# A change to a kernel

A Trainium2 kernel in raw Bass. Each change is traced through the code before it is run; then its result is given, and at the end why.

## The inputs

From the reference program:

~~~python
kernel_name = 'mk_decoder_postln_d1_seqx_r4_68b6b9'
~~~

The reference program's inputs, by name, type and shape:

~~~text
x: float32 [16, 112, 256]
ctx_1024: float32 [16, 375, 256]
L0_attn_ln0_w: float32 [256]
L0_attn_ln0_b: float32 [256]
L0_attn_ln1_w: float32 [4, 256]
L0_attn_ln1_b: float32 [4, 256]
L0_attn_ln2_w: float32 [4, 256]
L0_attn_ln2_b: float32 [4, 256]
L0_attn_time_decay: float32 [4, 256]
L0_attn_time_first: float32 [4, 256]
L0_attn_tmk: float32 [4, 256]
L0_attn_tmv: float32 [4, 256]
L0_attn_tmr: float32 [4, 256]
L0_attn_Wk: float32 [4, 256, 256]
L0_attn_Wv: float32 [4, 256, 256]
L0_attn_Wr: float32 [4, 256, 256]
L0_attn_Wo: float32 [4, 256, 256]
L0_attn_cmk: float32 [4, 256]
L0_attn_cmr: float32 [4, 256]
L0_attn_Wck: float32 [4, 1024, 256]
L0_attn_Wcv: float32 [4, 256, 1024]
L0_attn_Wcr: float32 [4, 256, 256]
L0_xattn_Wq: float32 [256, 256]
L0_xattn_bq: float32 [256]
L0_xattn_Wk: float32 [256, 256]
L0_xattn_bk: float32 [256]
L0_xattn_Wv: float32 [256, 256]
L0_xattn_bv: float32 [256]
L0_xattn_Wp: float32 [256, 256]
L0_xattn_bp: float32 [256]
L0_ffn_w_router: float32 [256, 8]
L0_ffn_w_gating: float32 [256, 8]
L0_ffn_w_gate: float32 [8, 256, 1024]
L0_ffn_w_up: float32 [8, 256, 1024]
L0_ffn_w_down: float32 [8, 1024, 256]
~~~

## The kernel

This version passes the check below. Parts that the changes do not touch are left out, as marked.

~~~python
from contextlib import ExitStack
import concourse.bass as bass
from concourse import mybir
from concourse.alu_op_type import AluOpType as ALU
FP32 = mybir.dt.float32
F32R = mybir.dt.float32r
ACT = mybir.ActivationFunctionType
AX = mybir.AxisListType
P = 128
B, T, C = 16, 112, 256
L, F = 4, 1024
CB = C // P
G = 4
GROUPS = B // G
# ... lines 15 to 21 left out
FT = F // P
NAMES = ["ln1w", "ln1b", "tmk", "tmv", "tmr", "td", "u", "ln2w", "ln2b", "cmk", "cmr", "w", "pmk", "pmr"]
PRM = {n: i for i, n in enumerate(NAMES)}
NPRM, NPRM_IN = len(NAMES), NAMES.index("w")
S = 375
STILES = 3
ST = S // STILES
CG = 2
H, D = 16, 16
E = 8
FB = F // P // 2
WH = 2 * CB * FB * P + FB * C
GATE_TEMP = 0.1
N = B * T
TILES = N // P
COLS = 512
GATE, UP, DOWN = 0, CB * FB * P, 2 * CB * FB * P
def part(w, j):
    return w[:, j * UP:(j + 1) * UP]
def route(pe, out, g, tiles):
    for i, k in enumerate(tiles):
        for b in range(CB):
            ins = pe.matmul(out[:, i * 2 * E:(i + 1) * 2 * E], g["x2t"][:, b, k * P:(k + 1) * P], g["wrt"][:, b, :],
                            start=b == 0, stop=b == CB - 1)
    ins.then_inc(g["r_done"], 1)
def logits_out(act, out, g, tiles):
    act.activation(g["logit"][:, :, tiles.start:tiles.stop, :].rearrange("p w k e -> p k w e"),
                   out[:, 0:len(tiles) * 2 * E].rearrange("p (k w e) -> p k w e", w=2, e=E), ACT.Copy)\
        .then_inc(g["logit_ready"], 1)
EARLY = range((GROUPS - 1) * G * T // P)
LATE = range(EARLY.stop, TILES)
def load_half(engine, raw, io, e, h, loaded):
    f = slice(h * FB * P, (h + 1) * FB * P)
    for j, name in enumerate(("w_gate", "w_up")):
        w = io[name].rearrange("e (b p) f -> p e b f", p=P)
        engine.dma_start(raw[:, j * CB * FB * P:(j + 1) * CB * FB * P].rearrange("p (b f) -> p b f", b=CB),
                         w[:, e, :, f]).then_inc(loaded, 16)
    w = io["w_down"].rearrange("e (f p) c -> p e f c", p=P)
    engine.dma_start(raw[:, 2 * CB * FB * P:WH].rearrange("p (f c) -> p f c", f=FB),
                     w[:, e, h * FB:(h + 1) * FB, :]).then_inc(loaded, 16)
def load_context(engine, io, ct, ct_in, j):
    engine.dma_start(ct[j % 2], io["ctx_t"][:, :, j * CG * S:(j + 1) * CG * S]).then_inc(ct_in[j % 2], 16)
def rwkv_phase(nc, g, io, ctx):
    tiles = ExitStack()
    with tiles:
        def sb(name, shape, dt=FP32):
            return tiles.enter_context(nc.sbuf_tensor(name, shape, dt))
        def sem(name):
            return ctx.enter_context(nc.semaphore(name))
        x = g["x"]
        ident = g["ident"]
# ... lines 73 to 78 left out
        st = {k: sb(f"st{k}", [T, G // 2, 6]) for k in (0, 1, 2)}
        moments = {k: st[k][:].rearrange("p i (e n) -> p (i e) n", n=3) for k in (0, 1, 2)}
# ... lines 81 to 86 left out
        shift = {k: sb(f"shift{k}", [T, G]) for k in (0, 1, 2)}
# ... lines 88 to 91 left out
        with nc.sbuf_tensor("mix_ck", [P, CB, G, T], FP32) as t:
            mixed["ck"] = t
        ckl = sb("ckl", [P, CB, G * T], F32R)
        with nc.sbuf_tensor("kf", [P, FT, G * T], FP32) as t:
# ... lines 96 to 111 left out
        diff = dk
        rw = [sb(f"rw{i}", [P, CB, G, T]) for i in range(2)]
        eu = sb("eu", [P, CB, G, T])
        e1b, e2b = sb("e1b", [P, CB, G, T1]), sb("e2b", [P, CB, G, T1])
        lnden, rec = e2b[:, :, :, 1:T1], e1b[:, :, :, 1:T1]
        aa = sb("aa", [P, CB, G, T1])
# ... lines 118 to 124 stand in the diff
                                          for n in ("stage_in", "whi_ready", "wlo_ready"))
        const_set = sem("const_set")
        lnstat = {k: sem(f"lnstat{k}") for k in (0, 1, 2)}
        lnlog = {k: sem(f"lnlog{k}") for k in (0, 1, 2)}
        lny0 = {k: sem(f"lny0{k}") for k in (0, 1, 2)}
# ... lines 130 to 150 left out
        def gpsimd(pool):
# ... lines 152 to 157 left out
            pool.memset(ident[:], 0.0).then_inc(const_set, 1)
            pool.wait_ge(const_set, 10)
            pool.memset(reset[:, :, 0:1], 2 * NEVER).then_inc(const_set, 1)
            pool.affine_select(out=ident[:], in_=ident[:], compare_op=ALU.not_equal, fill=1.0, base=0,
                               pattern=[[-1, P]], channel_multiplier=1).then_inc(const_set, 1)
        def sync(sp):
            xv = io["x"].rearrange("b t c -> t b c")
            def load_x(c):
                sp.dma_start(x[:, c * G:(c + 1) * G, :], xv[:, c * G:(c + 1) * G, :]).then_inc(x_in[c], 16)
            load_x(0)
            sp.dma_start(ln0w[:], io["ln0_w"].partition_broadcast(T)).then_inc(params_in, 16)
            sp.dma_start(ln0b[:], io["ln0_b"].partition_broadcast(T)).then_inc(params_in, 16)
            sp.dma_start(prm[:, :, :, 0:NPRM_IN], io["prm"]).then_inc(params_in, 16)
# ... lines 171 to 173 left out
            def load_stage(l, name):
# ... lines 175 to 177 left out
                sp.dma_start(stage[name], io["w_" + name][l].rearrange("p b c -> p (b c)")).then_inc(stage_in[name], 16)
            for l in range(STEPS // GROUPS):
# ... lines 180 to 184 left out
                for n, tile, used, per in uses:
                    if l:
                        sp.wait_ge(used, per * GROUPS * l)
                    w = io["w_" + n][l].rearrange("p b c -> p (b c)")
# ... lines 189 to 194 left out
            sp.dma_start(g["wkv"][:], io["wkv"]).then_inc(g["wkv_in"], 16)
            load_context(sp, io, g["ct"], g["ct_in"], 0)
        def vector(dve):
            attention_begins, attention = g["attention"]["vector"](dve)
            steps = [0]
            def did(ins):
                ins.then_inc(dve_step, 1)
                steps[0] += 1
                return steps[0]
            def after(n):
                dve.wait_ge(dve_step, n)
# ... lines 206 to 210 left out
            def stats(k, xc):
                for i in range(G // 2):
                    dve.bn_stats(st[k][:, i, :], xc[:, 2 * i:2 * i + 2, :].rearrange("p g c -> p c g"))\
                        .then_inc(lnstat[k], 1)
            def rsqrt(k, m):
                dve.wait_ge(lny0[k], m + 1)
                after(did(dve.tensor_tensor(yy[k][:], y0[k][:], y0[k][:], ALU.mult)))
                after(did(dve.scalar_tensor_tensor(yy[k][:], m2[k], C * EPS, yy[k][:], ALU.add, ALU.mult)))
                after(did(dve.scalar_tensor_tensor(rstd[k][:], yy[k][:], -3.0 * C, y0[k][:], ALU.add, ALU.mult)))
            def normalise(k, xc):
                for i in range(G):
                    n = did(dve.tensor_scalar(xc[:, i, :], xc[:, i, :], mean[k][:, i:i + 1], rstd[k][:, i:i + 1],
                                              ALU.subtract, ALU.mult))
                return n
            def set_shift(k):
                dve.scalar_tensor_tensor(shift[k][:], mean[k], -1.0, rstd[k][:], ALU.mult, ALU.mult)\
                    .then_inc(shift_ready[k], 1)
            def scale_and_bias(m):
                xc = chunk(m)
                n = did(dve.scalar_tensor_tensor(xc, xc, UNIT, ln0w[:].unsqueeze(1).broadcast_to([T, G, C]),
                                                 ALU.mult, ALU.mult))
                after(n)
                after(did(dve.tensor_tensor(xc, xc, ln0b[:].unsqueeze(1).broadcast_to([T, G, C]), ALU.add)))
            def input_stats(m):
                dve.wait_ge(x_in[m], 16)
# ... lines 236 to 247 left out
            def mix1(m):
                after(difference(m))
                for name, mu in zip(("k", "v", "r"), ("tmk", "tmv", "tmr")):
                    for b in range(CB):
                        dve.scalar_tensor_tensor(mixed[name][:, b], diff[:, b], param(m, b, mu),
                                                 h[1][:, b, :, 0:T], ALU.mult, ALU.add).then_inc(mix1_ready, 1)
            def mix2(m, i, name, mu):
                for b in range(CB):
                    dve.wait_ge(past_ready, 2 * CB * m + CB * i + b + 1)
                    dve.scalar_tensor_tensor(mixed[name][:, b], h[2][:, b, :, 1:T1], param(m, b, mu),
                                             mixed[name][:, b], ALU.mult, ALU.add).then_inc(mix2_ready, 1)
# ... lines 259 to 264 left out
            def wkv_arguments(m):
                n = 0
                if m % GROUPS == 0:
                    for b in range(CB):
                        n = did(dve.tensor_scalar(decay[:, b], reset[:], param(m, b, "w"), None, ALU.add))
                    after(n)
                dve.wait_ge(k_out, m + 1)
                n = did(dve.tensor_tensor_scan(flat(pp), flat(decay), flat(kp), 0.0, ALU.add, ALU.max))
# ... lines 273 to 276 left out
                for b in range(CB):
                    dve.scalar_tensor_tensor(du[:, b], kp[:, b, :, 1:T1], param(m, b, "u"),
                                             pp[:, b, :, 0:T], ALU.add, ALU.subtract).then_inc(arg_ready, 1)
# ... lines 280 to 286 left out
            def wkv_denominator(m):
                dve.wait_ge(exp_ready, 4 * m + 4)
                dve.tensor_tensor(tokens(dp), tokens(eu), at(bb, 0), ALU.add).then_inc(den_ready, 1)
# ... lines 290 to 294 left out
            def wkv_gated(m):
# ... lines 296 to 298 left out
                dve.scalar_tensor_tensor(du[:], th[:], 1.0, du[:], ALU.add, ALU.mult).then_inc(num_ready, 1)
# ... lines 300 to 310 left out
            def add_wkv(m):
                xc = chunk(m)
# ... lines 313 to 328 left out
            def gate_channel(m):
                for i in range(2):
# ... lines 331 to 334 left out
                    dve.scalar_tensor_tensor(cth[:, g2], cth[:, g2], 1.0,
                                             pair[3][0:T, i].rearrange("p (g c) -> p g c", c=C),
                                             ALU.add, ALU.mult).then_inc(cq_done, 1)
            def add_channel(m):
                xc = chunk(m)
# ... lines 340 to 446 left out
        def scalar(act):
# ... lines 448 to 452 left out
            def rsqrt0(k, m):
                act.wait_ge(lnstat[k], G // 2 * (m + 1))
                act.activation(lnv[k][:], m2[k], ACT.Ln, bias=eps[0:T, :], scale=1.0 / C).then_inc(lnlog[k], 1)
                act.wait_ge(lnlog[k], m + 1)
                act.activation(y0[k][:], lnv[k][:], ACT.Exp, scale=-0.5).then_inc(lny0[k], 1)
            def norm_out(k, m, banks, w, b_):
                for b in range(CB):
                    act.wait_ge(turned[k], CB * m + b + 1)
                    act.activation(h[k][:, b, :, 1:T1], padded(banks[:, b, 0:G * T]), ACT.Identity,
                                   bias=param(m, b, b_), scale=param(m, b, w)).then_inc(h_ready[k], 1)
# ... lines 463 to 469 left out
            def normalise(k, m):
                act.wait_ge(shift_ready[k], m + 1 if k else m)
                xc = x[:, (m % GROUPS) * G:(m % GROUPS + 1) * G, :]
# ... lines 473 to 499 left out
            def wkv_exp(m, what):
# ... lines 501 to 507 left out
                else:
                    act.activation(eu[:], rw[m % 2][:], ACT.Relu, bias=most[:], scale=-1.0).then_inc(side_ready, 1)
                    act.wait_ge(side_ready, m + 1)
                    act.activation(eu[:], eu[:], ACT.Exp, bias=most[:], scale=-1.0).then_inc(exp_ready, 1)
# ... lines 512 to 615 left out
        def tensor(pe):
# ... lines 617 to 633 left out
            def tokens_out(banks, src, w, ready, count, waits):
                for i in range(G):
                    for b in range(CB):
                        if i == 0 and b < waits:
                            pe.wait_ge(ready, count + b + 1)
                        ins = pe.matmul(banks[0:T, i // 2, (i % 2) * C:(i % 2 + 1) * C], src[:, b, i, :], w[:, b, :],
                                        start=b == 0, stop=b == CB - 1)
                return ins
# ... lines 642 to 667 left out
            for s in range(-3, STEPS + 1):
                m = s
                if valid(m):
# ... lines 671 to 675 left out
                    tokens_out(pair[0], rw[m % 2], wo, wkv_ready, m, 1).then_inc(wo_done, 1)
# ... lines 677 to 706 left out
                if valid(m):
# ... lines 708 to 710 left out
                    tokens_out(pair[3], mixed["cr"], wcr, mix2_ready, 4 * m, CB).then_inc(cr_done, 1)
# ... lines 712 to 725 left out
def attention_phase(nc, g, io, ctx):
    tiles = ExitStack()
    with tiles:
        def sb(name, shape, dt=FP32):
            return tiles.enter_context(nc.sbuf_tensor(name, shape, dt))
        def sem(name):
            return ctx.enter_context(nc.semaphore(name))
        x, ident = g["x"], g["ident"]
# ... lines 734 to 738 left out
        bias = sb("bias", [P, 3, C], F32R)
# ... lines 740 to 742 left out
        ct = g["ct"] + [sb("ct1", [P, CB, CG * S])[:]]
# ... lines 744 to 752 left out
        st = {i: sb(f"ast{i}", [T, G // 2, 6]) for i in (1, 2)}
        moments = {i: st[i][:].rearrange("p i (e n) -> p (i e) n", n=3) for i in (1, 2)}
        mean = {i: moments[i][:, :, 1] for i in (1, 2)}
        m2 = {i: moments[i][:, :, 2] for i in (1, 2)}
        lnv, y0, yy, rstd, shift = ({i: sb(f"{n}{i}", [T, G]) for i in (1, 2)}
                                    for n in ("alnv", "ay0", "ayy", "arstd", "ashift"))
        xt = sb("xt", [P, CB, G * T])
        qtop, qtotal, qrec, drec = (sb(n, [T, G * H]) for n in ("qtop", "qtotal", "qrec", "drec"))
        qt = [sb(f"qt{i}", [P, CB, G * T]) for i in range(2)]
        ot = xt
        qbanks = tiles.enter_context(nc.psum_tensor("qbanks", [P, 2, 512], FP32))
        proj = tiles.enter_context(nc.psum_tensor("proj", [P, 2 * STILES, C], FP32))
        kvp = tiles.enter_context(nc.psum_tensor("kvp", [P, 512], FP32))
        abanks = tiles.enter_context(nc.psum_tensor("abanks", [P, 2, 512], FP32))
# ... lines 767 to 773 left out
        cth_ready, ctl_ready = sem("acth_ready"), sem("actl_ready")
# ... lines 775 to 786 left out
        pj_done, x2_added, x2_ready = sem("pj_done"), sem("x2_added"), sem("x2_ready")
# ... lines 788 to 811 left out
        def sync(sp):
            xv = io["x"].rearrange("b t c -> t b c")
# ... lines 814 to 817 left out
            for j, name in enumerate(("bk", "bq", "bp")):
                sp.dma_start(rows[0:2, j, :], io[name].partition_broadcast(2)).then_inc(rows_in, 16)
            sp.dma_start(bv[:], io["bv"]).then_inc(bv_in, 16)
            for tile, name in ((wq, "wq"), (wp, "wp")):
                sp.dma_start(tile[:], io[name]).then_inc(w_in, 16)
            load_context(sp, io, ct, ct_in, 1)
# ... lines 824 to 826 left out
            sp.dma_start(g["wrt"][:], io["wrt"]).then_inc(g["wrt_in"], 16)
            load_half(sp, g["raw"][0], io, 0, 0, g["raw_in"][0])
            for j in range(2, B // CG):
                sp.wait_ge(ctl_ready, CG * (j - 1))
                load_context(sp, io, ct, ct_in, j)
                if j * CG % G == 0 and j * CG // G >= 2:
# ... lines 833 to 845 stand in the diff
                ins.then_inc(dve_step, 1)
                steps[0] += 1
                return steps[0]
            def after(n):
                dve.wait_ge(dve_step, n)
            def chunk(c):
                return x[:, c * G:(c + 1) * G, :]
            def tiles(banks):
                return banks[0:T].rearrange("p i (g c) -> p (i g) c", c=C)
# ... lines 855 to 858 left out
            def spread(t):
                return t[:].unsqueeze(2).broadcast_to([t.shape[0], t.shape[1], D])
            def split_rows(j, n):
# ... lines 862 to 864 left out
                n2 = did(dve.tensor_scalar(rowm[:, r], rowh[:, r], ident[:, 0:1], None, ALU.mult))
                after(max(n1, n2))
                dve.scalar_tensor_tensor(bias[:, r], rowl[:, r], ident[:, 1:2], rowm[:, r], ALU.mult, ALU.add)\
                    .then_inc(bias_ready, 1)
            def output_bias():
                dve.wait_ge(pbias_done, 1)
                after(did(dve.tensor_tensor(rows[0:2, 2, :], kvp[0:2, 0:C], rows[0:2, 2, :], ALU.add)))
                split_rows(2, 1)
            def block_diagonals(s):
                ps = kvp[:, 0:CB * (P + 1)].rearrange("p (b n) -> p b n", b=CB)
# ... lines 875 to 878 left out
                dve.tensor_tensor(kvbd[:, o], ps[:, :, 0:P], mask[:].unsqueeze(1).broadcast_to([P, CB, P]), ALU.mult)\
                    .then_inc(bd_ready, 1)
                dve.tensor_tensor(kcm[:, o], ps[:, :, P:P + 1].broadcast_to([P, CB, P // D]),
                                  mask[:, 0:P:D].unsqueeze(1).broadcast_to([P, CB, P // D]), ALU.mult)\
                    .then_inc(bd_ready, 1)
            def low_context(s):
                c0 = (s % CG) * S
# ... lines 886 to 888 left out
                dve.tensor_tensor(ctl[s % 2][:, :, 0:S], ct[s // CG % 2][:, :, c0:c0 + S], cth[s % 2][:, :, 0:S],
                                  ALU.subtract).then_inc(ctl_ready, 1)
            def k_arguments(s):
                ks = k[s % 2][:]
                ps = heads(proj[0:ST, 0:STILES, :])
                dve.wait_ge(proj_done, s + 1)
                dve.wait_ge(v2_ready, s + 1)
                after(did(dve.tensor_reduce(top[:], ps, AX.X, ALU.max)))
                if s >= 2:
                    dve.wait_ge(kv_done, s - 1)
                dve.tensor_tensor(heads(ks), ps, spread(top), ALU.subtract).then_inc(arg_ready, 1)
            def k_normalise(s):
                ks = k[s % 2][:]
                dve.wait_ge(exp_ready, s + 1)
                after(did(dve.tensor_reduce(total[:], heads(ks), AX.X, ALU.add)))
                after(did(dve.reciprocal(rec[:], total[:])))
                dve.tensor_tensor(heads(ks), heads(ks), spread(rec), ALU.mult).then_inc(k_ready, 1)
            def stats(i, c):
                xc = chunk(c)
                for j in range(G // 2):
                    dve.bn_stats(st[i][:, j, :], xc[:, 2 * j:2 * j + 2, :].rearrange("p g c -> p c g"))\
                        .then_inc(lnstat[i], 1)
            def rsqrt(i, c):
                dve.wait_ge(lny0[i], c + 1)
                after(did(dve.tensor_tensor(yy[i][:], y0[i][:], y0[i][:], ALU.mult)))
                after(did(dve.scalar_tensor_tensor(yy[i][:], m2[i], C * EPS, yy[i][:], ALU.add, ALU.mult)))
                after(did(dve.tensor_scalar(yy[i][:], yy[i][:], UNIT, 1.5, ALU.mult, ALU.add)))
                after(did(dve.tensor_tensor(rstd[i][:], yy[i][:], y0[i][:], ALU.mult)))
                dve.scalar_tensor_tensor(shift[i][:], mean[i], -1.0, rstd[i][:], ALU.mult, ALU.mult)\
                    .then_inc(shift_ready[i], 1)
            def add_input(c):
                dve.wait_ge(xin_in[c % 2], 16 * (c // 2 + 1))
                dve.tensor_tensor(chunk(c), chunk(c), xin[c % 2][:], ALU.add).then_inc(sum_done, 1)
# ... lines 922 to 930 left out
            def q_normalise(c):
                qc = q[c % 2][:]
                dve.wait_ge(qexp_ready, c + 1)
                after(did(dve.tensor_reduce(qtotal[:], heads(qc), AX.X, ALU.add)))
# ... lines 935 to 939 left out
            def attend(c):
# ... lines 941 to 944 left out
                dve.tensor_tensor(qc, qc, num[:], ALU.add).then_inc(o_ready, 1)
            def add_attention(c):
                dve.wait_ge(pj_done, c + 1)
                dve.tensor_tensor(chunk(c), chunk(c), tiles(abanks), ALU.add).then_inc(x2_added, 1)
                dve.wait_ge(x2_added, c + 1)
                stats(2, c)
            def low_x2(c):
                cols = slice(c * G * T, (c + 1) * G * T)
                dve.wait_ge(g["xh_ready"], c + 1)
                dve.tensor_tensor(g["xl"][:, :, cols], g["x2t"][:, :, cols], g["xh"][:, :, cols], ALU.subtract)\
                    .then_inc(g["xl_ready"], 1)
            def low_weights(j):
                dve.wait_ge(g["wh_ready"], j + 1)
                dve.tensor_tensor(part(g["wl"][0], j), part(g["raw"][0], j), part(g["wh"][0], j), ALU.subtract)\
# ... lines 959 to 968 left out
            def groups():
                times_up, low_h, combine_arguments, combine_weights, experts = g["expert"]["vector"](dve)
                dve.wait_ge(mask_set, 3)
                for n in range(B):
# ... lines 973 to 985 left out
                    if n + 2 < B:
# ... lines 987 to 1001 left out
                last = GROUPS - 1
# ... lines 1003 to 1027 left out
        def scalar(act):
# ... lines 1029 to 1036 left out
            def rsqrt0(i, c):
                act.wait_ge(lnstat[i], G // 2 * (c + 1))
                act.activation(lnv[i][:], m2[i], ACT.Ln, bias=eps[0:T, :], scale=1.0 / C).then_inc(lnlog[i], 1)
# ... lines 1040 to 1051 left out
            def high_x2(c):
                cols = slice(c * G * T, (c + 1) * G * T)
                act.wait_ge(g["x2t_ready"], c + 1)
                act.activation(g["xh"][:, :, cols], g["x2t"][:, :, cols], ACT.Copy).then_inc(g["xh_ready"], 1)
            def high_weights(j):
                if j == 0:
                    act.wait_ge(g["raw_in"][0], 48)
                act.activation(part(g["wh"][0], j), part(g["raw"][0], j), ACT.Copy).then_inc(g["wh_ready"], 1)
            def high_context(s):
# ... lines 1061 to 1066 left out
                act.activation(cth[s % 2][:, :, 0:S], ct[s // CG % 2][:, :, c0:c0 + S], ACT.Copy).then_inc(cth_ready, 1)
# ... lines 1068 to 1073 left out
            def groups():
                silu, high_h, combine_exp, experts = g["expert"]["scalar"](act)
                last = GROUPS - 1
# ... lines 1077 to 1084 left out
                for n in range(B - 1):
# ... lines 1086 to 1105 left out
                    if i == 0 and c1 is not None:
                        normalise(1, c1, x1_ready)
                        act.wait_ge(x1_turned, CB * (c1 + 1))
                        act.activation(xt[:], qbanks[:, :, 0:G * T], ACT.Copy).then_inc(xt_ready, 1)
# ... lines 1110 to 1113 left out
                act.wait_ge(arg_ready, B)
                act.activation(k[(B - 1) % 2][:], k[(B - 1) % 2][:], ACT.Exp).then_inc(exp_ready, 1)
# ... lines 1116 to 1147 left out
        def tensor(pe):
            def add_bias(out, j, tokens):
                return pe.matmul(out, onesr[:, 0:tokens], bias[:, j, :], start=False, stop=True)
            def project(s):
# ... lines 1152 to 1159 left out
                pe.wait_ge(ctl_ready, s + 1)
# ... lines 1161 to 1177 left out
            def turn(banks, src, done):
                for b in range(CB):
                    for i in range(G):
                        ins = pe.transpose(banks[:, b, i * T:(i + 1) * T], src[:, i, b * P:(b + 1) * P], ident[0:T, 0:T])
                    ins.then_inc(done, 1)
            def tokens_out(banks, src, w, j, done):
                for i in range(G):
                    out = banks[0:T, i // 2, (i % 2) * C:(i % 2 + 1) * C]
                    for b in range(CB):
                        pe.matmul(out, src[:, b, i * T:(i + 1) * T], w[:, b, :], start=b == 0, stop=False)
                    ins = add_bias(out, j, T)
                ins.then_inc(done, 1)
# ... lines 1190 to 1199 left out
            def turn_x2(c):
# ... lines 1201 to 1206 left out
                pe.wait_ge(x2_ready, c + 1)
# ... lines 1208 to 1217 left out
            def project_out(c):
                pe.wait_ge(ot_ready, c + 1)
                pe.wait_ge(bias_ready, 2)
                tokens_out(abanks, ot, wp, 2, pj_done)
# ... lines 1222 to 1234 left out
            last = GROUPS - 1
# ... lines 1236 to 1242 left out
            for n in range(B):
                i, c1, c2 = stage(n)
                if i == 1 and c1 is not None:
                    pe.wait_ge(xt_ready, c1 + 1)
                    tokens_out(qbanks, xt, wq, 1, q_done)
# ... lines 1248 to 1256 left out
                if n + 1 < B:
# ... lines 1258 to 1260 left out
                if n == B - 1:
# ... lines 1262 to 1273 left out
            turn_x2(last - 1)
            attend(last)
            gate_up(0, 0, 2)
            turn_out(last)
            gate_up(0, 0, 3)
            project_out(last)
# ... lines 1280 to 1282 left out
            pe.wait_ge(g["x2t_ready"], last)
            pe.wait_ge(den_read, GROUPS)
            route(pe, kvp, g, EARLY)
            turn_x2(last)
# ... lines 1287 to 1292 left out
        return {"gpsimd": gpsimd, "sync": sync, "vector": vector, "scalar": scalar, "tensor": tensor}
def expert_phase(nc, g, io, ctx):
    tiles_ = ExitStack()
    with tiles_:
        def sb(name, shape, dt=FP32):
# ... lines 1298 to 1306 stand in the diff
        sb("gap_w", [P, 8])
        wh, wl = g["wh"] + [sb("wh1", [P, WH], F32R)], g["wl"] + [sb("wl1", [P, WH], F32R)]
        sil = [sb(f"sil{i}", [P, COLS]) for i in range(2)]
        hf = [sb(f"hf{i}", [P, COLS]) for i in range(2)]
# ... lines 1311 to 1321 stand in the diff
        gu_done, sil_ready, hf_ready, hh_ready, hl_ready = (sem(n) for n in (
            "gu_done", "sil_ready", "hf_ready", "hh_ready", "hl_ready"))
        down_done, acc_done = sem("down_done"), sem("acc_done")
        lnstat, lnlog, lny0, shift_ready, out_ready, out_stored = (sem(n) for n in (
            "flnstat", "flnlog", "flny0", "fshift_ready", "out_ready", "out_stored"))
# ... lines 1327 to 1334 stand in the diff
        def columns(c):
# ... lines 1336 to 1345 stand in the diff
        def following(e, h):
            return (e, 1) if h == 0 else (e + 1, 0)
        def is_first(e):
            return isinstance(e, int) and e == 0
        def rounds(e):
            return range(AHEAD if is_first(e) else 0, STEPS_E)
        def banks(e, t, f):
            if is_first(e) and t < AHEAD:
                n = 2 * (t * FB + f)
                return bank[4 - n % 3], bank[4 - (n + 1) % 3]
            return bank[2 * (f % 2)], bank[2 * (f % 2) + 1]
        def split_here(e, t, f):
            if isinstance(e, int) and e == E - 1 and t > GROUPS:
                return None
            if is_first(e) and t < GROUPS:
                return SPLITS_0.get((t, f))
            return t % GROUPS - 1 if f == 1 and t % GROUPS else None
        def experts(engine, body):
            body(0)
            with engine.Fori(1, E - 1) as e:
                body(e)
            body(E - 1)
        def gpsimd(pool):
# ... lines 1369 to 1386 stand in the diff
            def did(ins):
                ins.then_inc(dve_step, 1)
                steps[0] += 1
                return steps[0]
            def after(n):
# ... lines 1392 to 1398 stand in the diff
                dve.wait_ge(logit_ready, 2)
                after(did(dve.tensor_scalar(logit[:, 1], logit[:, 1], 1.0 / GATE_TEMP, None, ALU.mult)))
                after(did(dve.tensor_reduce(top[:], lf, AX.X, ALU.max)))
                dve.tensor_tensor(lf, lf, top[:].unsqueeze(2).broadcast_to([P, 2 * TILES, E]), ALU.subtract)\
                    .then_inc(larg_ready, 1)
            def combine_weights():
                ct = cw[:].rearrange("p e k -> p k e")
                dve.wait_ge(lexp_ready, 1)
                after(did(dve.tensor_reduce(total[:], lf, AX.X, ALU.add)))
                after(did(dve.reciprocal(rec[:], total[:])))
                after(did(dve.tensor_tensor(lf, lf, rec[:].unsqueeze(2).broadcast_to([P, 2 * TILES, E]), ALU.mult)))
                after(did(dve.tensor_tensor(ct, logit[:, 0], logit[:, 1], ALU.mult)))
                after(did(dve.tensor_reduce(cws[:], ct, AX.X, ALU.add)))
                after(did(dve.tensor_scalar(cws[:], cws[:], 1e-9, None, ALU.add)))
# ... lines 1413 to 1419 stand in the diff
                dve.wait_ge(sil_ready, e * HID_E + n + 1)
                dve.wait_ge(gu_done, e * (2 * HID_E) + 2 * n + 2)
                reached(dve, hh_ready, e * HID_E + n - 1)
                reached(dve, hl_ready, e * HID_E + n - 1)
                dve.tensor_tensor(hf[i][:, 0:w], sil[i][:, 0:w], banks(e, t, f)[1][:, 0:w], ALU.mult).then_inc(hf_ready, 1)
            def low_h(e, n):
                t, f = n // FB, n % FB
                w = columns(t % GROUPS).stop - columns(t % GROUPS).start
# ... lines 1428 to 1447 stand in the diff
                        times_up(e, t, f)
                        low_h(e, t * FB + f - 1)
                        j = split_here(e, t, f)
# ... lines 1451 to 1468 stand in the diff
                    if i < k.stop - 1:
                        did(last)
                last.then_inc(lnstat, 1)
            def final_scale(c):
                k = slice(tiles(c).start, tiles(c).stop)
                dve.wait_ge(lny0, c + 1)
                after(did(dve.tensor_tensor(yy[:, k], y0[:, k], y0[:, k], ALU.mult)))
                after(did(dve.scalar_tensor_tensor(yy[:, k], mv[:, k, 1], EPS, yy[:, k], ALU.add, ALU.mult)))
                after(did(dve.tensor_scalar(yy[:, k], yy[:, k], -0.5, 1.5, ALU.mult, ALU.add)))
                after(did(dve.tensor_tensor(rstd[:, k], yy[:, k], y0[:, k], ALU.mult)))
                dve.scalar_tensor_tensor(shift[:, k], mv[:, k, 0], -1.0, rstd[:, k], ALU.mult, ALU.mult)\
                    .then_inc(shift_ready, 1)
# ... lines 1481 to 1491 stand in the diff
                final_scale(3)
            return times_up, low_h, combine_arguments, combine_weights, all_experts
        def scalar(act):
# ... lines 1495 to 1507 stand in the diff
                w = columns(t % GROUPS).stop - columns(t % GROUPS).start
                n = t * FB + f
                act.wait_ge(gu_done, e * (2 * HID_E) + 2 * n + 1)
                reached(act, hf_ready, e * HID_E + n - 1)
                act.activation(sil[f % 2][:, 0:w], banks(e, t, f)[0][:, 0:w], ACT.Silu).then_inc(sil_ready, 1)
            def expert(e):
                for t in rounds(e):
                    for f in range(FB):
                        silu(e, t, f)
                        high_h(e, t * FB + f - 1)
# ... lines 1518 to 1521 left out
            def combine_exp():
                act.wait_ge(larg_ready, 1)
                lf = logit[:].rearrange("p w k e -> p (w k e)")
                act.activation(lf, lf, ACT.Exp).then_inc(lexp_ready, 1)
            def rsqrt0(c):
                k = slice(tiles(c).start, tiles(c).stop)
                act.wait_ge(lnstat, c + 1)
                act.activation(lnv[:, k], mv[:, k, 1], ACT.Ln, bias=eps[:]).then_inc(lnlog, 1)
                act.wait_ge(lnlog, c + 1)
                act.activation(y0[:, k], lnv[:, k], ACT.Exp, scale=-0.5).then_inc(lny0, 1)
# ... lines 1532 to 1538 stand in the diff
                experts(act, expert)
                high_h(E - 1, HID_E - 1)
                act.wait_ge(eps_set, 1)
                act.preload_act_table_set(LN_EXP)
                rsqrt0(0)
                rsqrt0(1)
# ... lines 1545 to 1549 left out
        def tensor(pe):
            def gate_up(e, t, f):
                h, c = t // GROUPS, t % GROUPS
                w = columns(c).stop - columns(c).start
                ahead = is_first(e) and t < AHEAD
                n = t * FB + f
                if f == c == 0:
                    pe.wait_ge(wl_ready, e * SPLIT_E + 3 * h + 3)
                if f == h == 0 and is_first(e):
                    pe.wait_ge(xl_ready, -(-columns(c).stop // (G * T)))
                if ahead and n == 0:
                    pe.wait_ge(g["v01_ready"], B)
                reached(pe, hf_ready, e * HID_E + n - 1)
                for k, w0 in ((0, GATE), (1, UP)):
                    if ahead and k:
                        if n:
                            pe.wait_ge(sil_ready, n)
                        else:
                            pe.wait_ge(g["karg_ready"], B)
                    i = 0
                    for a, m in ((xh, wh), (xl, wh), (xh, wl)):
                        for b in range(CB):
                            o = w0 + b * FB * P + f * P
                            ins = pe.matmul(banks(e, t, f)[k][:, 0:w], m[h][:, o:o + P], a[:, b, columns(c)],
                                            start=i == 0, stop=i == 3 * CB - 1)
# ... lines 1575 to 1608 stand in the diff
    with ExitStack() as ctx:
        g = {
            "x": ctx.enter_context(nc.sbuf_tensor("x", [T, B, C], FP32)),
            "ident": ctx.enter_context(nc.sbuf_tensor("ident", [P, P], FP32)),
            "raw": [ctx.enter_context(nc.sbuf_tensor(f"raw{i}", [P, WH], FP32)) for i in range(2)],
# ... lines 1614 to 1620 stand in the diff
        g["stage"] = {"ck": g["raw"][0][:, 0:CB * F], "cv": g["raw"][1][:, 0:CB * F]}
        cols = CB * CG * S
        g["ct"] = [g["raw"][1][:, 0:cols].rearrange("p (b n) -> p b n", b=CB)]
        g["wkv"] = g["raw"][1][:, cols:cols + CB * 2 * C].rearrange("p (b n) -> p b n", b=CB)
        phases = ExitStack()
# ... lines 1626 to 1633 stand in the diff
        expert = g["expert"] = expert_phase(nc, g, io, phases)
        with phases:
            block = phases.enter_context(nc.Block())
            @block.gpsimd
            def _(pool):
                rwkv["gpsimd"](pool)
# ... lines 1640 to 1656 left out
def lay_out(inputs):
# ... lines 1658 to 1668 left out
    out["ctx_t"] = np.ascontiguousarray(a["ctx_1024"].reshape(B * S, CB, P).transpose(2, 1, 0))
# ... lines 1670 to 1677 left out
    return out
def kernel(**inputs):
    import concourse.bacc as bacc
    from concourse.bass_utils import run_bass_kernel_spmd
    nc = bacc.Bacc("TRN2", target_bir_lowering=False, num_devices=1)
# ... lines 1683 to 1689 stand in the diff
    return r.results[0]["out_x"]
~~~

## The check

Each version is built for the chip and then run in the instruction-level simulator with its race detector on. The run must end, and the outputs must be finite and agree with the reference within bounds. A version can fail by a data race, a semaphore race, a deadlock, NaN or inf, wrong values, a read of memory that it has not written, or a refusal by the build. The simulator fills memory that was never written with NaN and refuses most reads of bytes that still belong to an earlier tile.

## Change 1, to the kernel above

~~~diff
--- before.py
+++ after.py
@@ -118,7 +118,7 @@
         bb = sb("bb", [P, CB, G, T1])
         pair = [tiles.enter_context(nc.psum_tensor(f"pair{i}", [P, 2, 512], FP32)) for i in range(4)]
         params_in = sem("params_in")
-        x_in = [sem(f"x_in{c}") for c in range(GROUPS)]
+        x_in = g["group_in"] = [sem(f"group_in{c}") for c in range(GROUPS)]
         wexp_done, w_ready = sem("wexp_done"), sem("w_ready")
         w_in = {n: sem("w_in_" + n) for n in ("k", "v", "r", "o", "cr")}
         stage_in, whi_ready, wlo_ready = ({w: sem(f"{n}_{w}") for w in ("ck", "cv")}
@@ -833,13 +833,8 @@
                     c = j * CG // G
                     sp.wait_ge(sum_done, c - 1)
                     load_x(c)
-            for c in range(GROUPS):
-                if c == 2:
-                    sp.wait_ge(ctl_ready, B - CG)
-                    load_half(sp, g["raw"][1], io, 0, 1, g["raw_in"][1])
-                sp.wait_ge(x2_ready, c + 1)
-                sp.dma_start(io["x2"].rearrange("(s t) c -> t s c", t=T)[:, c * G:(c + 1) * G, :],
-                             x[:, c * G:(c + 1) * G, :]).then_inc(g["x2_kept"], 16)
+            sp.wait_ge(ctl_ready, B - CG)
+            load_half(sp, g["raw"][1], io, 0, 1, g["raw_in"][1])
         def vector(dve):
             steps = [0]
             def did(ins):
@@ -1298,9 +1293,9 @@
             return tiles_.enter_context(nc.sbuf_tensor(name, shape, dt))
         def sem(name):
             return ctx.enter_context(nc.semaphore(name))
-        x, ident, raw, raw_in, x2_kept = g["x"], g["ident"], g["raw"], g["raw_in"], g["x2_kept"]
+        ident, raw, raw_in = g["ident"], g["raw"], g["raw_in"]
         eps = sb("eps4", [P, 1])
-        xh, xl, xt, logit, acc = g["xh"], g["xl"], g["x2t"], g["logit"], g["acc"]
+        xh, xl, acc, logit = g["xh"], g["xl"], g["x2t"], g["logit"]
         top, total, rec = (sb(n, [P, 2 * TILES]) for n in ("ltop", "ltotal", "lrec"))
         cw = sb("cw", [P, E, TILES])
         cws, cwr = sb("cws", [P, TILES]), sb("cwr", [P, TILES])
@@ -1311,11 +1306,17 @@
         sb("gap_h", [P, 56])
         hh = [sb(f"hh{i}", [P, FB, COLS], F32R) for i in range(2)]
         hl = [sb(f"hl{i}", [P, FB, COLS], F32R) for i in range(2)]
-        xk = sb("xk", [P, TILES, C])
+        normed = sb("normed", [P, TILES, C])
         st, mv = sb("fst", [P, TILES, 6]), sb("fmv", [P, TILES, 2])
         lnv, y0, yy, rstd, shift = (sb(n, [P, TILES]) for n in ("flnv", "fy0", "fyy", "frstd", "fshift"))
-        bank = [tiles_.enter_context(nc.psum_tensor(f"fbank{i}", [P, 512], FP32)) for i in range(8)]
-        eps_set, xk_in = sem("feps_set"), sem("xk_in")
+        cwt, cwb, part_out = sb("cwt", [E * TILES, P]), sb("cwb", [P, N]), sb("part_out", [P, CB, COLS])
+        pairs = [tiles_.enter_context(nc.psum_tensor(f"fbanks{i}", [P, 2, COLS], FP32)) for i in range(4)]
+        bank = [pairs[i // 2][:, i % 2] for i in range(8)]
+        turned_cw = bank[6][0:E * TILES, 0:P]
+        eps_set = sem("feps_set")
+        cw_turned, cwt_ready, cw_kept = (sem(n) for n in ("cw_turned", "cwt_ready", "cw_kept"))
+        cw_in = g["group_in"]
+        weighed, out_turned = sem("weighed"), sem("out_turned")
         xl_ready, logit_ready = g["xl_ready"], g["logit_ready"]
         larg_ready, lexp_ready, cw_ready = sem("larg_ready"), sem("lexp_ready"), sem("cw_ready")
         wh_ready, wl_ready = g["wh_ready"], g["wl_ready"]
@@ -1327,8 +1328,7 @@
         dve_step = sem("fdve_step")
         STEPS_E = 2 * GROUPS
         HID_E = STEPS_E * FB
-        DOWN_E = TILES
-        ACC_E = 2 * TILES
+        DOWN_E = ACC_E = STEPS_E
         SPLIT_E = 6
         AHEAD = 2
         SPLITS_0 = {(2, 1): 0, (2, 2): 1, (3, 1): 2}
@@ -1336,10 +1336,9 @@
             return slice(c * COLS, min((c + 1) * COLS, N))
         def tiles(c):
             return range(c * COLS // P, min((c + 1) * COLS, N) // P)
-        def downs(t):
-            return t // GROUPS * (TILES // 2) + 2 * (t % GROUPS)
-        def accs(t):
-            return t // GROUPS * TILES + 4 * (t % GROUPS)
+        def tokens_out(c, k):
+            i = k - tiles(c).start
+            return pairs[c][:, i // 2, (i % 2) * C:(i % 2 + 1) * C]
         def reached(engine, semaphore, count):
             if not isinstance(count, int) or count > 0:
                 engine.wait_ge(semaphore, count)
@@ -1369,18 +1368,27 @@
             pool.wait_ge(g["sum_done"], GROUPS)
             pool.memset(eps[:], EPS).then_inc(eps_set, 1)
         def sync(sp):
+            def load_weights(e, c):
+                sp.dma_start(cwb[:, columns(c)], io["cw"][:, columns(c)].rearrange("(o e) n -> o e n", o=1)[:, e, :]
+                             .broadcast_to([P, columns(c).stop - columns(c).start])).then_inc(cw_in[c], 16)
+            sp.wait_ge(cwt_ready, 1)
+            sp.dma_start(io["cw"].rearrange("e (k p) -> (e k) p", p=P), cwt[:]).then_inc(cw_kept, 16)
+            sp.wait_ge(cw_kept, 16)
+            for c in range(GROUPS):
+                load_weights(0, c)
             with sp.Fori(1, E) as e:
                 for h in range(2):
                     sp.wait_ge(wh_ready, SPLIT_E * e - SPLIT_E + 3 * h + 3)
                     sp.wait_ge(wl_ready, SPLIT_E * e - SPLIT_E + 3 * h + 3)
                     load_half(sp, raw[h], io, e, h, raw_in[h])
-            sp.wait_ge(x2_kept, 16 * GROUPS)
-            sp.dma_start(xk[:], io["x2"].rearrange("(k p) c -> p k c", p=P)).then_inc(xk_in, 16)
+                for c in range(GROUPS):
+                    sp.wait_ge(acc_done, e * ACC_E + c - GROUPS + 1)
+                    load_weights(e, c)
             for c in range(GROUPS):
                 k = slice(tiles(c).start, tiles(c).stop)
                 sp.wait_ge(out_ready, c + 1)
                 sp.dma_start(io["out"].rearrange("b t c -> (b t) c").rearrange("(k p) c -> p k c", p=P)[:, k, :],
-                             acc[:, k, :]).then_inc(out_stored, 16)
+                             normed[:, k, :]).then_inc(out_stored, 16)
             sp.wait_ge(out_stored, 16 * GROUPS)
         def vector(dve):
             steps = [0]
@@ -1392,7 +1400,7 @@
                 dve.wait_ge(dve_step, n)
             def low_weights(e, h, j):
                 reached(dve, wh_ready, e * SPLIT_E + 3 * h + j + 1)
-                reached(dve, down_done, e * DOWN_E + downs(h * GROUPS - GROUPS))
+                reached(dve, down_done, e * DOWN_E + (h - 1) * GROUPS)
                 dve.tensor_tensor(part(wl[h], j), part(raw[h], j), part(wh[h], j), ALU.subtract).then_inc(wl_ready, 1)
             lf = logit[:].rearrange("p w k e -> p (w k) e")
             def combine_arguments():
@@ -1413,7 +1421,9 @@
                 after(did(dve.reciprocal(cwr[:], cws[:])))
                 dve.tensor_tensor(ct, ct, cwr[:].unsqueeze(2).broadcast_to([P, TILES, E]), ALU.mult)\
                     .then_inc(cw_ready, 1)
-                dve.wait_ge(cw_ready, 1)
+            def keep_weights():
+                dve.wait_ge(cw_turned, 1)
+                dve.tensor_copy(cwt[:], turned_cw).then_inc(cwt_ready, 1)
             def times_up(e, t, f):
                 n, i = t * FB + f, f % 2
                 w = columns(t % GROUPS).stop - columns(t % GROUPS).start
@@ -1428,20 +1438,18 @@
                 dve.wait_ge(hh_ready, e * HID_E + n + 1)
                 dve.tensor_tensor(hl[t % 2][:, f, 0:w], hf[f % 2][:, 0:w], hh[t % 2][:, f, 0:w], ALU.subtract)\
                     .then_inc(hl_ready, 1)
-            def accumulate(e, t, start):
-                for i, k in enumerate(tiles(t % GROUPS)):
-                    if i % 2 == 0:
-                        dve.wait_ge(down_done, e * DOWN_E + downs(t) + i // 2 + 1)
-                    ps = bank[4 + 2 * (t % 2) + i // 2][:, (i % 2) * C:(i % 2 + 1) * C]
-                    own = e if t >= 0 else e - 1
-                    a, w = acc[:, k, :], cw[:, own, k:k + 1]
-                    if start:
-                        ins = dve.tensor_scalar(a, ps, w, None, ALU.mult)
-                    else:
-                        if i == 0:
-                            dve.wait_ge(acc_done, e * ACC_E + accs(t - GROUPS + 1))
-                        ins = dve.scalar_tensor_tensor(a, ps, w, a, ALU.mult, ALU.add)
-                    ins.then_inc(acc_done, 1)
+            def accumulate(e, t):
+                c = t % GROUPS
+                w = columns(c).stop - columns(c).start
+                dve.wait_ge(down_done, e * DOWN_E + t + 1)
+                if 0 <= t < GROUPS:
+                    dve.wait_ge(cw_in[c], e * 16 + 32)
+                reached(dve, acc_done, e * ACC_E + t)
+                dve.tensor_tensor(part_out[:, :, 0:w], pairs[2 + t % 2][:, :, 0:w],
+                                  cwb[:, columns(c)].unsqueeze(1).broadcast_to([P, CB, w]), ALU.mult).then_inc(weighed, 1)
+                dve.wait_ge(weighed, e * ACC_E + t + 1)
+                dve.tensor_tensor(acc[:, :, columns(c)], acc[:, :, columns(c)], part_out[:, :, 0:w], ALU.add)\
+                    .then_inc(acc_done, 1)
             def expert(e):
                 for t in rounds(e):
                     for f in range(FB):
@@ -1451,18 +1459,15 @@
                         if j is not None:
                             e_, h_ = following(e, t // GROUPS)
                             low_weights(e_, h_, j)
+                        if is_first(e) and t == AHEAD and f == 1:
+                            keep_weights()
                         if f == FB - 1:
-                            accumulate(e, t - 2, is_first(e) and t - 2 < GROUPS)
-                    if isinstance(e, int) and e == E - 1 and t == STEPS_E - 2:
-                        final_stats(0)
+                            accumulate(e, t - 2)
             def final_stats(c):
                 k = tiles(c)
-                xc = xk[:, k.start:k.stop, :]
-                dve.wait_ge(xk_in, 16)
-                dve.wait_ge(acc_done, (E - 1) * ACC_E + accs(STEPS_E - GROUPS + c) + len(k))
-                after(did(dve.tensor_tensor(xc, xc, acc[:, k.start:k.stop, :], ALU.add)))
+                dve.wait_ge(out_turned, c + 1)
                 for i in k:
-                    last = did(dve.bn_stats(st[:, i, :], xk[:, i, :]))
+                    last = did(dve.bn_stats(st[:, i, :], tokens_out(c, i)))
                 after(last)
                 for i in k:
                     last = dve.bn_aggr(mv[:, i, :], st[:, i, :])
@@ -1481,11 +1486,12 @@
             def all_experts():
                 experts(dve, expert)
                 low_h(E - 1, HID_E - 1)
+                final_stats(0)
+                accumulate(E - 1, STEPS_E - 2)
+                final_scale(0)
                 final_stats(1)
-                accumulate(E - 1, STEPS_E - 2, False)
-                final_scale(0)
                 final_stats(2)
-                accumulate(E - 1, STEPS_E - 1, False)
+                accumulate(E - 1, STEPS_E - 1)
                 final_scale(1)
                 final_stats(3)
                 final_scale(2)
@@ -1495,13 +1501,13 @@
             def high_weights(e, h, j):
                 if j == 0:
                     act.wait_ge(raw_in[h], 48 * e + 48)
-                reached(act, down_done, e * DOWN_E + downs(h * GROUPS - GROUPS))
+                reached(act, down_done, e * DOWN_E + (h - 1) * GROUPS)
                 act.activation(part(wh[h], j), part(raw[h], j), ACT.Copy).then_inc(wh_ready, 1)
             def high_h(e, n):
                 t, f = n // FB, n % FB
                 w = columns(t % GROUPS).stop - columns(t % GROUPS).start
                 if f == 0:
-                    reached(act, down_done, e * DOWN_E + downs(t - 1))
+                    reached(act, down_done, e * DOWN_E + t - 1)
                 act.wait_ge(hf_ready, e * HID_E + n + 1)
                 act.activation(hh[t % 2][:, f, 0:w], hf[f % 2][:, 0:w], ACT.Copy).then_inc(hh_ready, 1)
             def silu(e, t, f):
@@ -1532,7 +1538,7 @@
             def final_norm(c):
                 act.wait_ge(shift_ready, c + 1)
                 for k in tiles(c):
-                    ins = act.activation(acc[:, k, :], xk[:, k, :], ACT.Identity, bias=shift[:, k:k + 1],
+                    ins = act.activation(normed[:, k, :], tokens_out(c, k), ACT.Identity, bias=shift[:, k:k + 1],
                                          scale=rstd[:, k:k + 1])
                 ins.then_inc(out_ready, 1)
             def all_experts():
@@ -1575,34 +1581,53 @@
                             i += 1
                     ins.then_inc(gu_done, 1)
             def down(e, t):
-                h = t // GROUPS % 2
-                reached(pe, acc_done, e * ACC_E + accs(t - 1))
+                h, c = t // GROUPS % 2, t % GROUPS
+                w = columns(c).stop - columns(c).start
+                reached(pe, acc_done, e * ACC_E + t - 1)
                 if is_first(e) and t == 0:
                     pe.wait_ge(hf_ready, AHEAD * FB)
-                for i, k in enumerate(tiles(t % GROUPS)):
+                if is_first(e) and t == 1:
+                    pe.wait_ge(cwt_ready, 1)
+                for b in range(CB):
                     n = 0
-                    if i == 2 and is_first(e) and t == 0:
+                    if b and is_first(e) and t == 0:
                         pe.wait_ge(logit_ready, 2)
                     for f in range(FB):
-                        if i == 0:
+                        if b == 0:
                             pe.wait_ge(hl_ready, e * HID_E + t * FB + f + 1)
                         for a, m in ((hh, wh), (hh, wl), (hl, wh)):
-                            ins = pe.matmul(bank[4 + 2 * (t % 2) + i // 2][:, (i % 2) * C:(i % 2 + 1) * C],
-                                            a[t % 2][:, f, i * P:(i + 1) * P],
-                                            m[h][:, DOWN + f * C:DOWN + (f + 1) * C], start=n == 0,
-                                            stop=n == 3 * FB - 1)
+                            o = DOWN + f * C + b * P
+                            ins = pe.matmul(pairs[2 + t % 2][:, b, 0:w], m[h][:, o:o + P], a[t % 2][:, f, 0:w],
+                                            start=n == 0, stop=n == 3 * FB - 1)
                             n += 1
-                    if i % 2:
-                        ins.then_inc(down_done, 1)
+                ins.then_inc(down_done, 1)
+            def turn_weights():
+                pe.wait_ge(cw_ready, 1)
+                pe.transpose(turned_cw, cw[:].rearrange("p e k -> p (e k)"), ident[:]).then_inc(cw_turned, 1)
+            def turn_tokens(c):
+                pe.wait_ge(acc_done, (E - 1) * ACC_E + GROUPS + c + 1)
+                if c < 2:
+                    pe.wait_ge(hf_ready, E * HID_E - 2 + c)
+                for k in tiles(c):
+                    for b in range(CB):
+                        ins = pe.transpose(tokens_out(c, k)[:, b * P:(b + 1) * P], acc[:, b, k * P:(k + 1) * P], ident[:])
+                ins.then_inc(out_turned, 1)
             def expert(e):
                 for t in rounds(e):
                     for f in range(FB):
                         gate_up(e, t, f)
+                        if is_first(e) and t == AHEAD and f == 0:
+                            turn_weights()
+                    if isinstance(e, int) and e == E - 1 and t == STEPS_E - 1:
+                        turn_tokens(0)
                     down(e, t - 1)
             def all_experts():
                 down(0, 0)
                 experts(pe, expert)
+                turn_tokens(1)
                 down(E - 1, STEPS_E - 1)
+                turn_tokens(2)
+                turn_tokens(3)
             return gate_up, all_experts
         return {"gpsimd": gpsimd, "sync": sync, "vector": vector, "scalar": scalar, "tensor": tensor}
 def build(nc, io):
@@ -1614,7 +1639,6 @@
             "ct_in": [ctx.enter_context(nc.semaphore(f"ct_in{i}")) for i in range(2)],
             "wkv_in": ctx.enter_context(nc.semaphore("wkv_in")),
             "raw_in": [ctx.enter_context(nc.semaphore(f"raw_in{i}")) for i in range(2)],
-            "x2_kept": ctx.enter_context(nc.semaphore("x2_kept")),
         }
         for n in ("x2_turned", "x2t_ready", "xh_ready", "xl_ready", "wh_ready", "wl_ready", "wrt_in", "r_done", "logit_ready"):
             g[n] = ctx.enter_context(nc.semaphore(n))
@@ -1626,8 +1650,7 @@
         rwkv = rwkv_phase(nc, g, io, phases)
         g["xh"], g["xl"] = (ctx.enter_context(nc.sbuf_tensor(n, [P, CB, N], F32R)) for n in ("xh", "xl"))
         g["wh"], g["wl"] = ([ctx.enter_context(nc.sbuf_tensor(n, [P, WH], F32R))] for n in ("wh0", "wl0"))
-        g["acc"] = ctx.enter_context(nc.sbuf_tensor("acc", [P, TILES, C], FP32))
-        g["x2t"] = g["acc"][:].rearrange("p k c -> p (k c)").rearrange("p (b n) -> p b n", b=CB)
+        g["x2t"] = ctx.enter_context(nc.sbuf_tensor("acc", [P, CB, N], FP32))[:]
         g["wrt"] = ctx.enter_context(nc.sbuf_tensor("wrt", [P, CB, 2 * E], FP32))
         g["logit"] = ctx.enter_context(nc.sbuf_tensor("logit", [P, 2, TILES, E], FP32))
         attention = g["attention"] = attention_phase(nc, g, io, phases)
@@ -1683,7 +1706,7 @@
     arrays = lay_out(inputs)
     io = {n: nc.dram_tensor(f"in_{n}", a.shape, mybir.dt.from_np(a.dtype), kind="ExternalInput").ap()
           for n, a in arrays.items()}
-    io["x2"] = nc.dram_tensor("x2_kept", (N, C), FP32, kind="Internal").ap()
+    io["cw"] = nc.dram_tensor("cw_kept", (E, N), FP32, kind="Internal").ap()
     io["out"] = nc.dram_tensor("out_x", (B, T, C), FP32, kind="ExternalOutput").ap()
     build(nc, io)
     r = run_bass_kernel_spmd(nc, [{f"in_{n}": a for n, a in arrays.items()}], core_ids=[0])
~~~

### Trace

1. Hunks in order.
 - `x_in` becomes `g["group_in"]`, four semaphores reused later as `cw_in`.
 - Attention sync: the x2 store and the `x2_kept` increments are dropped; `load_half` of raw[1] is kept behind `ctl_ready >= B - CG`.
 - Expert buffers: `acc` is now `g["x2t"]` [P, CB, N]; `xk` becomes `normed`; new `cwt` [112, P], `cwb` [P, N], `part_out` [P, 2, 512]. Banks become four two-bank `pairs`. `turned_cw` is in bank 6.
 - `DOWN_E = ACC_E = 8`; `tokens_out(c, k)` lies in `pairs[c]`.
 - Sync: cw store, broadcast loads, output from `normed`.
 - Vector: `keep_weights`, new `accumulate`, `final_stats` reading PSUM.
 - Scalar: new `down_done` counts, `final_norm` from PSUM.
 - Tensor: `down` with swapped operands, `turn_weights`, `turn_tokens`.
 - `build`/`kernel`: `x2_kept` removed, `acc` reshaped, `io["cw"]` (E, N).

2. Sizes. N = 16·112 = 1792, TILES = 14, E·TILES = 112. Old `xk` is 14·256·4 = 14336 B and `normed` is the same. New: `cwt` 512 B, `cwb` 7168 B, `part_out` 4096 B, together 11776 B per partition. Expert tensors visible: `wh1`, `wl1` (WH = 2·2·4·128 + 4·256 = 3072, so 12288 B each), `sil` and `hf` 8192 B, `hh` and `hl` 4·4·512·4 = 32768 B, `normed` 14336 B. That sums to 79872 B. Shared: x 16384, raw 24576, xh and xl 28672, wh0 and wl0 24576, acc 14336, ident 512, about 109056 B. With 11776 B more the total is about 200.7 KB, that is 196 KiB, plus small tensors under 3 KiB. The Trainium skill gives about 208 KiB usable, so the printed sum fits; omitted gap tensors could add to it.

3. Layout of the phases. Does a new expert tensor overlay live attention memory? `expert_phase` opens its own `tiles_` stack after attention's closes, so its tensors overlay attention's. `gap_w` and `gap_h` show hand-placed overlaps: experts' early tensors (`cw`, `wh1`, `sil`, `hf`, `hh`) come first in order and are not displaced. The new buffers stand after `mv`, `lnv` and the rest, at the position after `normed`. `cwt`'s first write follows `cw_turned`, after attention on every engine's queue. `cwb`'s first write is a DMA after `cwt_ready`. `part_out` is written by vector after `down_done`. All are late, so overlay alone does not race if attention's reads have finished by then: tensor's `turn_weights` is at t = 2 of expert 0, after all attention work.

4. Semaphore reuse. `x_in[c]` got 16 from `load_x(c)`; vector waits `x_in[m] >= 16` in `input_stats`. Only one load per c in rwkv, so the base is 16. `load_weights(0, c)` makes 32, e makes 16e + 32. `accumulate` waits `cw_in[c] >= e·16 + 32` for 0 <= t < 4. For e = 0: 32, right. For t = -2 or -1 (the previous expert's t = 6, 7) no wait is needed: those columns c = 2, 3 of the previous expert were waited for at t = 2, 3. The attention `load_x` uses another list (`xin_in`), so the count stands.

5. The broadcast slot. `load_weights(e, c)` waits `acc_done >= 8e + c - 3`. Expert e-1's second pass over c is step t = 4 + c, whose `acc_done` count is 8(e-1) + 4 + c + 1 = 8e + c - 3. Exact. The multiply reading `cwb` precedes through `weighed`. Does the sync queue deadlock? Loop trip e waits for `wh_ready`/`wl_ready` of expert e-1 (6e), then `load_half(e)`, then `acc_done` up to 8e (last step of e-1). Step 7 of e-1 is accumulated inside expert e at t = 1, f = FB-1. That needs weights of expert e half 0, split by `low_weights` from `split_here(e-1, t >= 5)`, whose raw data are loaded in trip e before the `acc_done` waits. Half 1 of e is split at t = 1, 2, 3 of expert e; its raw load was also issued earlier in trip e. No cycle. At e = 1 the half-1 split of e = 0 uses SPLITS_0. For trip e+1, half 0 needs wh count 6(e+1) - 6 + 3, expert e's half 0, already satisfied. Fine.

6. Expert 0 load and DRAM. sync: cwt store, wait `cw_kept` 16, loads. The store's DRAM view `"e (k p) -> (e k) p"` groups non-adjacent names e and k; for (E, N) row stride N = 14·128, e stride 1792 = 14·k stride 128, so it merges. `cwt` row e·14 + k from `cw` flattened `"p e k -> p (e k)"` matches. The load: `io["cw"][:, cols]` viewed "o e n", `[:, e, :]` gives [1, n], broadcast to [P, n]. The outermost zero-stride dim is 128, legal as a source. Expert 0's first `load_half` for e = 1 now queues behind `cwt_ready`; `cwt_ready` comes in vector at t = 2, f = 1. Does anything before need trip 1's load? `SPLITS_0` splits (0, 1) from raw[1], loaded by attention. The next half load is needed at t = 5. Fine.

7. `turn_weights` and bank 6. It occurs after gate_up(0, 2, 0), before down(0, 1). Which banks are in use? For AHEAD, `banks` uses bank 4, 3, 2; at t >= 2 banks 0–3. down(0, 0) writes `pairs[2]` (banks 4, 5); down(0, 1) writes `pairs[3]` (banks 6, 7), waiting `cwt_ready >= 1`. `down(0, 0)` is called in `all_experts` before the loop. Previous users of bank 6 are attention's: qbanks 0–1, proj 6·256 fp32 = 6144 B, banks 2–4, kvp 5, abanks 6–7. Last reader of abanks is `add_attention(last)`. Route LATE follows turn_x2(last), and tensor's `turn_weights` waits `cw_ready`, which follows both routes' logits and the x2 reads. Closed. `ident` is P×P and `cw` is [128, 112], so the transpose output [112, 128] has K = 128; legal.

8. Deadlock around it. Vector at t = 2: f = 0 times_up waits `gu_done` for (2, 0); f = 1 times_up then low_h, split, keep_weights. `cw_ready` comes from `combine_weights`, issued by vector before. Its caller is in the left-out groups; formerly the same vector function waited on `cw_ready` itself, and accumulate at t = 2, f = 3 needed `cw`, so it precedes t = 2. Tensor needs only `cw_ready`, then gate_up(2, 1), which lets times_up(2, 1) pass. keep_weights then waits `cw_turned`. down(0, 1) is after gate_up(2, 3), which needs `hf_ready` from times_up(2, 1), before keep_weights; and (2, 3) waits count 0·32 + 11 - 1, times_up(2, 1), already issued. No cycle.

9. `acc` is `x2t`, accumulated onto from e = 0, so the residual is included. Is the old x2t content x2 complete and still read? `x2t` is read by pe route (fp32), act `high_x2`, vector `low_x2`. Accumulate's first write is columns 0–511 at t = 2 of expert 0. Route LATE reads the last tiles, 12..13 and EARLY 0..9 plus 10; EARLY = range(3·448/128 = 10), LATE 10..13. Routes complete before `logit_ready` 2. Vector's `combine_arguments` waits that. The act read for c completes with `xh_ready`, waited on in `low_x2`; vector's own `low_x2` read finished by `xl_ready`, and PE waits xl. For the write to columns 0–511, low_x2(0), (1) are covered: `xl_ready >= ceil(512/448) = 2` on pe, then gu_done. Columns 512–1023 need 3, 1024–1535 need 4. Closed. The layout [P, CB, N] with channel b·128 + p in partition matches `down` with weights stationary: out partition = channel within b, `o = DOWN + f·C + b·P`.

10. `down` timing: count per step is one. `accumulate(e, t-2)` waits `down_done >= 8e + t + 1`. PE waits `acc_done >= 8e + t - 1` before writing pairs[2 + t%2], previous user t-2, whose acc count is 8e + t - 1. Right. Since `acc` add follows `weighed`, which read PSUM, it is ordered. At t = -1 of expert e: down(e, -1): h = -1//4 % 2 = 1, c = 3; `w` 256; `a[t % 2]` = 1; counts with hl: e·32 - 4 + f + 1. Right. `part_out` WAR: `reached(acc_done, 8e + t)`. For e a register and t = -2 the count is 8e - 2. Right; for e = 0 and negative t, is `accumulate` called? rounds(0) starts at 2, so t-2 = 0. Good. `0 <= t` guards skip the wait.

11. down(0, 0): b = 1 waits `logit_ready` 2 because kvp bank 5 holds the logits. b = 0 uses bank 4, used by ahead gate_up: n = 0 uses bank 4 and 3, cycling 4, 3, 2. `hf_ready >= 8` frees them. The later `banks` for t = 2 are 0–3, freed likewise: bank 0, 1 were qbanks. down(0, 0) itself precedes. Where does route LATE write? Left out; the passing code's wait on `logit_ready` before bank 5 (i == 2) remains at the same bank. Bank layout is unchanged: i//2 = b.

12. `high_weights`/`low_weights` slot: `reached(down_done, 8e + (h-1)·4)`. For h = 0: 8e - 4, meaning expert e-1's step 3 done, the half-0 user. For h = 1: 8e, expert e-1 complete. Right. The vector split of half 1 of e occurs at t = 1, f = 1 and needs down(e-1, 7), issued by PE in e at t = 0 end. It is fine. `high_h` f = 0: `8e + t - 1`, that down(t-2) is done, the hh[t%2] user. Right.

13. The tail. PE at e = 7, t = 7: after gate_up all f, `turn_tokens(0)` waits `acc_done >= 7·8 + 5 = 61`, step 4 of expert 7. Vector's accumulate(7, 4) is at t = 6, f = 3. Good. c = 0 also waits `hf_ready >= 8·32 - 2 = 254`: hf total 256; (7, f = 2) is n = 30, count 7·32 + 31 = 255; n = 29 (f = 1) is 254. pairs[0] = banks 0, 1 are used by even f (bank 2·(f%2)): f = 2 uses banks 0, 1 and its reader times_up(7, 2) makes count 255, not 254. Does 254 really leave f = 2 unread? HID_E = 8·4 = 32; E·HID_E - 2 + c = 256 - 2 + 0 = 254. times_up increments once per n = 0..255; after global n = 254 (f = 2) the count is 255. So `turn_tokens(0)` waits for f = 1's reading only. Is `hf_ready` ever offset by another increment?

14. Other increments: `hf_ready` is a local expert semaphore, incremented in `times_up` only in the printed lines, and every (e, t, f) runs once: expert 0's t < 2 from attention's groups, 8 of them (`hf_ready >= AHEAD·FB` in down(0, 0)), and the rest from `rounds`. Its other uses agree: `high_h` waits e·32 + n + 1, so n = 30 needs 255. `gate_up` itself waits e·HID_E + n - 1 before writing n, meaning n-2 read: for n = 31, count 254 = n = 29 done. So at `turn_tokens(0)` the 254 wait is already met by gate_up(7, 7, 3), and adds nothing. Banks 0, 1 hold f = 2's gate and up, still to be read by act's silu (bank 0) and vector's times_up (bank 1). Does the 61 on `acc_done` cover it? Accumulate(7, 4) is at t = 6, before times_up(7, ·). No.

15. Does another wait on PE order it? After gate_up(7, 7, 3), the only waits are acc_done 61 and hf 254. gate_up(7, 7, 3) only waits 254. PE therefore may overwrite bank 0/1 right after gate_up f = 3, while silu(7, 2) waits `gu_done` of f = 2 and times_up follows. gate_up f = 3 takes 2·3·2 = 12 matmuls of 256 columns, about 12·0.11 = 1.3 µs to 2.6 µs; silu of 256 columns takes about 0.4 to 0.5 µs plus high_h, times_up 256 columns about 0.4 µs. In practice vector may finish before, but nothing orders it. For c = 1, 255 likewise is f = 2's count, while banks 2, 3 are read by f = 3 (256); turn_tokens(1) sits before down(7, 7) but after down(7, 6), which waits `hl_ready` for step 6 only.

16. Check whether down(7, 6) orders turn_tokens(1): `hl_ready` of (6, 3) is count 7·32 + 28, low_h of n = 27 is issued after times_up(7, 0). `acc_done >= 61` too. Neither covers times_up(7, 3). `acc_done >= 62` for c = 1: step 5 accumulated at t = 7, f = 3, after times_up(7, 3) on vector: body order is times_up(7, 3), low_h, then accumulate(7, 5). accumulate's wait at 62 therefore comes after times_up(7, 3) in vector's queue. VectorE is strict FIFO and accumulate's low_h waits hh, so for c = 1 the read is done in queue order, though completion is signalled by `weighed`/`acc_done`, later instructions of the same queue. For c = 0, `acc_done >= 61` is at t = 6, f = 3, truly before.

17. Correction on the wait in step 14: E·HID_E is 256 with E = 8, so 254 stands. The race for c = 0: the first transpose writes pairs[0] bank 0 columns 0–127, where silu's read of bank 0 is ordered only by hf 255, and bank 1 by times_up f = 2. A detector that tracks ordering by semaphores sees PE's write against scalar's and vector's reads with no path.

18. The rest of the tail. final_stats waits `out_turned`; `bn_stats` reads PSUM [P, 256], legal. pairs[2] for turn_tokens(2): `acc_done` 63, step 6 accumulated, its reads of pairs[2] done. pairs[3]: 64. PE down(7, 7) precedes and writes pairs[3]. Vector: final_stats(0), accumulate(6), final_stats(1), (2), accumulate(7): PE turn_tokens(2) comes after down(7, 7), needing acc 63 - 1; no cycle. `final_norm` reads PSUM on act while vector reads another pair: pairs[c] differ by c; after `shift_ready`. `normed` is fp32. These close.

19. Weighing. The riskiest other accesses close: the `acc`/`x2t` alias by `xl_ready` and the logits, `cwb` by `acc_done`, bank 6 by `cw_ready`. What stays open is `turn_tokens(0)`, whose `pe.wait_ge(hf_ready, E * HID_E - 2 + c)` is 254 where f = 2's banks are freed by 255. It is a PSUM overwrite that no printed wait orders, and no deadlock or count precedes it. The forecast is a data race on banks 0 and 1 in the last expert's last round.

Verdict before the run: it fails with a data race (chance of passing: 22 in 100).

### Result

The version failed with a data race.

~~~text
PsumBankConflict: PSUM bank conflict (core 0): Activation READ(fbanks0) and the earlier PE WRITE(fbanks0) both use PSUM bank 0, partitions 0-31, and nothing orders them: the earlier instruction is PE instruction #8609 and engine Activation is only synchronized with PE instructions through #8589.
Prior Instruction I-12678 :  PE Matmult out=[dt.float32@fbanks0_set+128:[[1024, 128], [1, 128]]] in=[dt.float32@ident_set:[[128, 128], [1, 128]], dt.float32@acc_set+1792:[[3584, 128], [1, 128]]] start_tensor_calc=True stop_tensor_calc=True is_transpose=True tile_size=(128, 128) tile_position=(0, 0) 
Current Instruction I-5897 : ACT Activation wait:S[hf_ready]>=253 out=[dt.float32@sil0_set:[[512, 128], [1, 256]]] in=[dt.float32@fbanks0_set:[[1024, 128], [1, 256]], 0, 1, 0] func=ActivationFunctionType.Silu  update:S[sil_ready]++1
~~~

## Trying a fix

Step 14 found this fault. The message's Silu, waiting for `hf_ready` 253, reads bank 0 for n = 30; the transpose into `fbanks0` at column 128 was let through at 254. Banks 0 and 1 need 255; banks 2 and 3 need 256, so `- 2` becomes `- 1`.

~~~diff
--- before.py
+++ after.py
@@ -1608,5 +1608,5 @@
                 pe.wait_ge(acc_done, (E - 1) * ACC_E + GROUPS + c + 1)
                 if c < 2:
-                    pe.wait_ge(hf_ready, E * HID_E - 2 + c)
+                    pe.wait_ge(hf_ready, E * HID_E - 1 + c)
                 for k in tiles(c):
                     for b in range(CB):
~~~

Count 255 follows the multiply for n = 30, which waits for its Silu, so both reads of `pairs[0]` come before `turn_tokens(0)`; 256 does the same for `pairs[1]`. Neither multiply needs `down(7, 6)`: the `high_h` of round 7 needs `down_done` 62, from step 5, already issued. No deadlock follows and no space changes. The remaining risk is a second fault in the tail or wrong final values that the early stop hid. Chance of passing: 88 in 100.

The patched version passed the check.

The run confirms that 255 at c = 0 closes the conflict and that the tail hid no second fault the check meets; the patched version was not run on a chip. The patch cures the fault. Its 256 at c = 1, where the first try said banks 2 and 3 "need 256", repeats order that `acc_done` 62 already gives, and no run tested it alone. No part of the change is given up.

## Why change 1 failed

The Trainium skill's PSUM page supplies the rule: two engines that use one bank and quadrant must be ordered by a semaphore. Before the change nothing on the tensor queue wrote banks 0 to 3 after the last `gate_up`, since the final normalisation read `xk` in SBUF. Results on a chip could be wrong: by that page an overlap raises `PSUM_COLLISION`, and a late Silu would read transposed data.

The trace in hindsight. The forecast was right, by the real cause: steps 13 to 17 decided it.

Step 6 is false in "groups non-adjacent names e and k": in the order e, k, p the two stand side by side, which is why the strides merge as the step then computes. Step 9 is false in "12..13 and EARLY 0..9 plus 10": EARLY is 0..9 and LATE is 10..13, as the same step later says. Step 10 is loose in "accumulate(e, t-2) waits `down_done >= 8e + t + 1`": that holds for the function's own `t`, and the call with t - 2 waits for 8e + t - 1.

Step 15's doubt about c = 1 was closed by step 16: `acc_done` >= 62 follows `times_up(7, 7, 3)` on the vector queue. The pass of the patched version fits the closings of the other steps under this checker, though not on a chip. Step 3's hand-placed overlaps and step 15's timings were guesses; step 11 rested partly on left-out lines.

To carry over. When a change reuses PSUM banks at the tail of a pipelined loop, compute which iteration last reads each bank and check that at least one wait ahead of the new write can pass only after that read, not merely after the one before it.
